# A change to a kernel

A Trainium2 kernel in raw Bass. Each change is traced through the code before it is run; then its result is given, and at the end why.

## The inputs

The reference program's inputs, by name, type and shape:

~~~text
x: float32 [32, 64, 512]
ctx_1024: float32 [32, 64, 128]
mask_SxS2_ff0: float32 [64, 64]
L0_attn_Wq_d: float32 [512, 12]
L0_attn_bq_d: float32 [12]
L0_attn_W_qk: float32 [12, 128]
L0_attn_b_qk: float32 [128]
L0_attn_Wkv_d: float32 [512, 4]
L0_attn_bkv_d: float32 [4]
L0_attn_Wv_u: float32 [4, 512]
L0_attn_bv_u: float32 [512]
L0_attn_Wo: float32 [512, 512]
L0_attn_bo: float32 [512]
L0_ffn_W_up: float32 [512, 512]
L0_ffn_gate_w: float32 [4, 512]
L0_ffn_expert_bias: float32 [4]
L0_ffn_lora_A: float32 [4, 8, 512]
L0_ffn_lora_B: float32 [4, 512, 8]
L1_attn_up_w: float32 [128, 512]
L1_attn_gate_w: float32 [128, 512]
L1_attn_local_point: float32 [128]
L1_attn_local_approx_output: float32 [512, 128]
L1_attn_fuse_weight: float32 [512, 128, 6]
L1_attn_discount_factor: float32 [6]
L1_attn_ffn_gate_w: float32 [1248, 512]
L1_attn_ffn_up_w: float32 [1248, 512]
L1_attn_ffn_down_w: float32 [512, 1248]
L1_xattn_Wq: float32 [64, 64]
L1_xattn_Wk: float32 [64, 64]
L1_xattn_Wv: float32 [64, 64]
L1_xattn_Wskip: float32 [64, 64]
L1_ffn_gate_w: float32 [512, 8]
L1_ffn_up_w: float32 [512, 1024]
L1_ffn_down_w: float32 [1024, 512]
L1_ffn_fc1_w: float32 [512, 256]
L1_ffn_fc2_w: float32 [256, 512]
L1_ffn_expert_w: float32 [256, 256]
L1_ffn_ln_gamma: float32 [512]
L1_ffn_ln_beta: float32 [512]
~~~

## The kernel

This version passes the check below. Parts that the changes do not touch are left out, as marked.

~~~python
import math
from contextlib import ExitStack
import concourse.bass as bass
from concourse import mybir
F32 = mybir.dt.float32
F16 = mybir.dt.float16
BF16 = mybir.dt.bfloat16
ALU = mybir.AluOpType
ACT = mybir.ActivationFunctionType
AX = mybir.AxisListType
NSEQ, S, D = 32, 64, 512
TOK = NSEQ * S
NT = TOK // 128
KB = D // 128
NC = 4
TC = NT // NC
# ... lines 17 to 64 left out
def wait_apart(eng, sem, value, marks):
    eng.wait_ge(sem, value)
    eng.sem_inc(marks, 1)
def norm_tile(nc, held, xn, t):
    return nc.vector.tensor_scalar(xn, held.X[:, t, :], held.mv[:, t, 0:1], held.rstd[:, t, 0:1],
# ... lines 70 to 78 left out
def rstd_chunk(nc, pool, held, c, stats, steps):
    pool.wait_ge(stats, (2 * TC + 1) * (c + 1))
    rstd_steps(nc, pool, held, slice(TC * c, TC * c + TC), steps)
def rstd_steps(nc, pool, held, tiles, steps):
    nc.gpsimd.tensor_scalar(held.ve[:, tiles], held.mv[:, tiles, 1], EPS, None, ALU.add).then_inc(held.rs_ready, 1)
# ... lines 84 to 110 left out
def update_tile(v, nc, held, c, i, ready, x_sum, scale, read, marks, credit=1):
    t = TC * c + i
    v.wait_ge(ready, t + 1)
    nc.vector.scalar_tensor_tensor(held.X[:, t, :], x_sum, 1.0 / scale, held.X[:, t, :],
                                   ALU.mult, ALU.add).then_inc(read, 1)
    stats_tile(v, nc, held, c, i, read, t + 1 + credit, marks)
def stats_tile(v, nc, held, c, i, read, read_at, marks):
    apart, stats = marks
    k = (2 * TC + 1) * c + 2 * i
    wait_apart(v, read, read_at, apart)
    nc.vector.bn_stats(held.st[:, i, :], held.X[:, TC * c + i, :]).then_inc(stats, 1)
    wait_apart(v, stats, k + 1, apart)
    nc.vector.bn_aggr(held.mvc[:, i, :], held.st[:, i, :]).then_inc(stats, 1)
    if i == TC - 1:
        v.wait_ge(stats, k + 2)
        nc.vector.tensor_scalar(held.mv[:, bass.ds(TC * c, TC), :], held.mvc[:], 1.0, None, ALU.mult).then_inc(stats, 1)
NU = 2 * TC
UH = H // 2
def soft_unit(nc, v, sems, bufs, u, slot, credit=0):
# ... lines 130 to 133 left out
    nc.vector.tensor_reduce(top[:, slot, :], scores, AX.X, ALU.max).then_inc(top_ready, 1)
# ... lines 135 to 142 left out
def transpose_unit(nc, pe, held, sems, p_t, prob, u, slot):
    exp_ready, pt_ready, t_ready = sems
    pe.wait_ge(exp_ready, u + 1)
    for b in range(2):
        pe.wait_ge(pt_ready, 2 * u + b + 1)
# ... lines 148 to 152 left out
def high_pt(nc, act, sems, pt, p_t, u, slot, credit=0):
    t_ready, v_ready, pt_high = sems
    for b in range(2):
        act.wait_ge(t_ready, 2 * u + b + 5)
        if b == 0:
            act.wait_ge(v_ready, u + 1 + credit)
        nc.scalar.activation(pt[0][:, slot, b, :], p_t[:, b, :], ACT.Copy, scale=PS).then_inc(pt_high, 1)
def low_pt(nc, v, pt_high, pt_ready, pt, p_t, u, slot):
    for b in range(2):
        v.wait_ge(pt_high, 2 * u + b + 1)
        nc.vector.scalar_tensor_tensor(pt[1][:, slot, b, :], p_t[:, b, :], PS, pt[0][:, slot, b, :],
                                       ALU.mult, ALU.subtract).then_inc(pt_ready, 1)
def stage_a(nc, held, a):
    with ExitStack() as es:
        def sb(name, shape, dt=F32):
            return es.enter_context(nc.sbuf_tensor("a_" + name, shape, dt))
        def sem(name):
            held.used_up.append(nc.alloc_semaphore("a_" + name))
            return held.used_up[-1]
        def pb(name, shape):
            return es.enter_context(nc.psum_tensor("a_" + name, shape, F32))
# ... lines 174 to 186 left out
        pt = [sb("pt_high", [128, 3, 2, D], F16), sb("pt_low", [128, 3, 2, D], F16)]
# ... lines 188 to 217 left out
        vb_clear, xn_ready, tr_ready, xt_ready, lat_ready, kf_ready, kh_ready, keys_ready, bd_ready, vt_ready, \
            vb_high, vb_ready, q_ready, q_high, q_low, s_ready, top_ready, m_ready, mx_ready, st_ready, exp_ready, \
            pt_high, pt_ready, v_ready, rec_ready, z_ready, zt_ready, zt_high, zt_low, o_ready, x_read, bn_ready, \
            stats, wc_high, wc_split, x_stats, bd_clear, bd_in, kq_clear, id_ready, pat, cast, wkq_ready, wqk_ready, wv_ready, \
            fold_ready, wvo_read, y_high, y_low, growth_ready, growth_exp, delta_ready, par_v, masks_ready, next_clear, kt_in, cd_in, next_high, next_ks, next_low, next_vb, par_a, par_b, par_c = (sem(n) for n in (
                "vb_clear", "xn_ready", "tr_ready", "xt_ready", "lat_ready", "kf_ready", "kh_ready", "keys_ready",
                "bd_ready", "vt_ready", "vb_high", "vb_ready", "q_ready", "q_high", "q_low", "s_ready", "top_ready",
                "m_ready", "mx_ready", "st_ready", "exp_ready", "pt_high", "pt_ready", "v_ready", "rec_ready",
                "z_ready", "zt_ready", "zt_high", "zt_low", "o_ready", "x_read", "bn_ready", "stats", "wc_high", "wc_split", "x_stats", "bd_clear", "bd_in",
# ... lines 227 to 229 left out
        wc_in = sem("wc_in")
        x_in = [sem(f"x_in_{q}") for q in range(NC)]
# ... lines 232 to 238 left out
        after = {N: [("P", NC - 1, 1), ("Y", NC - 1, 2)], N + 1: [("P", NC - 1, 2)]}
# ... lines 240 to 254 left out
        held.rs_steps = 4 * NC - 2
# ... lines 256 to 259 left out
        with nc.Block() as block:
            @block.sync
            def _(sp):
                def fetch(dst, src, signal):
                    sp.dma_start(dst, src).then_inc(signal, 16)
                def fetch_x(q):
                    fetch(held.X[:, TC * q:TC * q + TC, :],
# ... lines 267 to 308 left out
            def _(pool):
# ... lines 310 to 321 left out
                def rstd(c):
                    tiles = slice(TC * c, TC * c + TC)
                    pool.wait_ge(x_stats, 2 * TC * (c + 1))
                    nc.gpsimd.tensor_scalar(held.ve[:, tiles], held.mv[:, tiles, 1], EPS, None,
                                            ALU.add).then_inc(held.rs_ready, 1)
# ... lines 327 to 329 left out
                def low_p(n):
                    pool.wait_ge(pt_high, n + 1)
                    nc.gpsimd.tensor_tensor(pt[1][:, n % 3, :, :], ex[:, n % 2, :, :], pt[0][:, n % 3, :, :],
                                            ALU.subtract).then_inc(pt_ready, 1)
# ... lines 334 to 358 left out
                def rstd_next(c):
                    tiles = slice(TC * c, TC * c + TC)
                    pool.wait_ge(stats, TC * (c + 1))
                    nc.gpsimd.tensor_scalar(held.ve[:, tiles], held.mv[:, tiles, 1], EPS, None,
                                            ALU.add).then_inc(held.rs_ready, 1)
                    pool.wait_ge(held.rs_ready, 2 * NC + 2 * c + 1)
                    nc.gpsimd.tensor_tensor(held.rstd[:, tiles, 0], held.ve[:, tiles], held.mhalf[:, tiles],
                                            ALU.pow).then_inc(held.rs_ready, 1)
                halves = [(slice(64 * h, 64 * h + 64), h) for h in range(2)]
                bn, vn, cn = held.b_bd, held.b_vb, held.b_cd[:, 0, :, :]
                def next_step(m):
                    if m < 2:
                        nc.gpsimd.memset(vn[m], 0.0).then_inc(next_clear, 1)
                    elif m == 2:
                        pool.wait_ge(next_clear, 2)
                        pool.wait_ge(pt_ready, N - 12)
# ... lines 375 to 393 left out
                    elif m == 8:
                        pool.wait_ge(next_vb, 1)
                        pool.wait_ge(pt_ready, N - 2)
# ... lines 397 to 400 left out
                    else:
                        pool.wait_ge(pt_ready, N - 1)
# ... lines 403 to 409 left out
                for n in range(N):
# ... lines 411 to 417 left out
                    if n in (N - 6, N - 3):
                        rstd_next(0 if n == N - 6 else 1)
                rstd_next(2)
                pool.wait_ge(held.rs_ready, 4 * NC - 2)
            @block.vector
            def _(v):
                made = 0
                def step(ins):
                    nonlocal made
                    made += 1
                    ins.then_inc(cast, 1)
                def stats_x(c):
                    v.wait_ge(x_in[c], 16)
                    for i in range(TC):
                        nc.vector.bn_stats(xst[:, i, :], held.X[:, TC * c + i, :]).then_inc(x_stats, 1)
# ... lines 433 to 459 left out
                def values(c):
                    v.wait_ge(vt_ready, c + 1)
                    v.wait_ge(vb_clear, 4)
                    if c >= 2:
                        v.wait_ge(v_ready, 2 * TC * (c - 1))
# ... lines 465 to 468 left out
                    for h in range(2):
                        r = slice(64 * h, 64 * h + 64)
                        v.wait_ge(vb_high, 2 * c + h + 1)
                        nc.vector.tensor_tensor(vb[1][r, c % 2, :, h, 0:DL], vt[r], vb[0][r, c % 2, :, h, 0:DL],
                                                ALU.subtract).then_inc(vb_ready, 1)
# ... lines 474 to 478 left out
                def peak(n):
# ... lines 480 to 482 left out
                    nc.vector.tensor_reduce(top[:, n % 2, :], p_s[:].rearrange("p b (h k) -> p (b h) k", k=S),
                                            AX.X, ALU.max).then_inc(top_ready, 1)
                def norm_z(t):
                    c, i = t // TC, t % TC
                    sums = p_v[:, 0:2 * UH * (DL + 1)].rearrange("p (s h n) -> p s h n", s=2, n=DL + 1)
                    v.wait_ge(v_ready, 2 * t + 2)
                    nc.vector.reciprocal(rec[:], sums[:, :, :, DL]).then_inc(rec_ready, 1)
                    if c:
                        v.wait_ge(zt_ready, c)
                    v.wait_ge(rec_ready, t + 1)
                    nc.vector.tensor_tensor(z[:, i, :, :, :], sums[:, :, :, 0:DL],
                                            rec[:].rearrange("p s (h a) -> p s h a", a=1)
                                            .broadcast_to([128, 2, UH, DL]), ALU.mult).then_inc(z_ready, 1)
# ... lines 496 to 499 left out
                def update(c, i):
                    t = TC * c + i
                    v.wait_ge(o_ready, t + 1)
                    nc.vector.scalar_tensor_tensor(held.X[:, t, :], bank(("P" if c == NC - 1 else "O", c, i)), 1.0 / (AS * WS),
                                                   held.X[:, t, :], ALU.mult, ALU.add).then_inc(x_read, 1)
                def measure(c, i):
                    t = TC * c + i
                    v.wait_ge(x_read, t + 1)
                    nc.vector.bn_stats(held.st[:, i, :], held.X[:, t, :]).then_inc(bn_ready, 1)
                    v.wait_ge(bn_ready, t + 1)
                    nc.vector.bn_aggr(held.mv[:, t, :], held.st[:, i, :]).then_inc(stats, 1)
# ... lines 511 to 520 left out
                def latent_weights():
# ... lines 522 to 529 left out
                    nc.vector.tensor_scalar(held.kq_bias[:], kq_raw, held.ident[:, 96 + 2 * QL:97 + 2 * QL], AS,
                                            ALU.add, ALU.mult).then_inc(wkq_ready, 1)
                def query_weights():
                    qr = slice(96, 97 + 2 * QL)
                    step(nc.vector.tensor_scalar(wqk_s[qr, :, :], wqk_raw[qr, :, :], WS, None, ALU.mult))
                    v.wait_ge(cast, made)
# ... lines 536 to 541 left out
                    v.wait_ge(cast, made)
# ... lines 543 to 565 left out
                def split_bvo():
# ... lines 567 to 570 left out
                    v.wait_ge(cast, made)
                    nc.vector.scalar_tensor_tensor(held.bvo[:], bvo_h, held.ident[0:2, 1:2], bvo,
                                                   ALU.mult, ALU.subtract).then_inc(wvo_read, 1)
                def make_onehot():
                    v.wait_ge(par_c, 160)
                    v.wait_ge(pat, 17)
                    step(nc.vector.tensor_reduce(held.mask_b[:], sel_b, AX.X, ALU.add))
                    step(nc.vector.tensor_reduce(mask_top, mask4, AX.X, ALU.max))
                    for m in (0, 64):
                        step(nc.vector.tensor_tensor(held.onehot[:, m:m + 64], held.ident[:, 0:64], held.ident[:, 64:128],
                                                     ALU.add))
                    v.wait_ge(cast, made)
                    nc.vector.tensor_scalar(held.mask_bs[:], held.mask_b[:], AS, None, ALU.mult).then_inc(masks_ready, 1)
                    step(nc.vector.tensor_scalar(mask4, mask4, mask_top, DH ** 0.5 * XS * AS, ALU.subtract, ALU.mult))
                def make_masks():
                    v.wait_ge(cast, made)
                    step(nc.vector.tensor_copy(held.mk01[:], mask4))
                    v.wait_ge(cast, made)
                    step(nc.vector.tensor_tensor(mask_rest, mask4, held.mk01[:], ALU.subtract))
                    v.wait_ge(cast, made)
                    step(nc.vector.tensor_copy(held.mk01[64:128, :], mask_rest[64:128, :]))
                    step(nc.vector.tensor_copy(held.mk2[:], mask_rest))
                    v.wait_ge(cast, made)
# ... lines 594 to 620 left out
                def after_peak(c, j):
# ... lines 622 to 641 left out
                    if c == NC - 1:
                        for t in ((0, 1), (2, 3), (4, 5), (6,), (7,), (8,), (9,), (10, 11))[j]:
                            measure(t // TC, t % TC)
                        if j == 7:
                            update(c, 0)
                            measure(c, 0)
# ... lines 648 to 655 left out
                step(nc.vector.tensor_reduce(held.mask_a[:], sel_a, AX.X, ALU.add))
                step(nc.vector.tensor_reduce(sel_q, held.ident[:, 96 + QL:96 + 2 * QL], AX.X, ALU.add))
                step(nc.vector.tensor_reduce(held.sel_low[:], held.ident[:, 32:64], AX.X, ALU.add))
                nc.vector.tensor_copy(held.ident16[:], held.ident[:]).then_inc(id_ready, 1)
                v.wait_ge(cast, made)
                step(nc.vector.tensor_tensor(held.sel_low[:], held.sel_low[:], sel_q, ALU.add))
                step(nc.vector.tensor_scalar(not_q, sel_q, -1.0, 1.0, ALU.mult, ALU.add))
                v.wait_ge(cast, made)
# ... lines 664 to 684 left out
                for n in range(N + 2):
# ... lines 686 to 695 left out
                    if n == N + 1:
                        update(NC - 1, 1)
                        low_y(2)
                        measure(NC - 1, 1)
                update(NC - 1, 2)
                low_y(3)
                measure(NC - 1, 2)
                update(NC - 1, 3)
                measure(NC - 1, 3)
                v.wait_ge(stats, NT)
            @block.scalar
            def _(act):
# ... lines 708 to 759 left out
                def expo(n):
                    act.wait_ge(st_ready, n + 1)
                    if n >= 2:
                        act.wait_ge(pt_ready, n - 1)
                    nc.scalar.activation(ex[:, n % 2, :, :], p_st[:], ACT.Exp,
                                         scale=DL ** -0.5 / (AS * AS)).then_inc(exp_ready, 1)
                def high_p(n):
                    act.wait_ge(exp_ready, n + 1)
                    if n >= 3:
                        act.wait_ge(v_ready, n - 2)
                    nc.scalar.activation(pt[0][:, n % 3, :, :], ex[:, n % 2, :, :], ACT.Copy).then_inc(pt_high, 1)
# ... lines 771 to 822 left out
            def _(pe):
                def claim(use):
# ... lines 825 to 831 left out
                    if kind == "V":
                        pe.wait_ge(vb_ready, 2 * c + 2)
# ... lines 834 to 871 left out
                def turn_z(c):
                    pe.wait_ge(z_ready, TC * c + TC)
# ... lines 874 to 896 left out
                def turn_y(i):
                    pe.wait_ge(z_ready, TC * (NC - 1) + i + 1)
# ... lines 899 to 983 left out
                def attend(n):
                    c, i, slot = n // 8, n % 8 // 2, n % 2
                    pe.wait_ge(pt_ready, n + 1)
                    pe.wait_ge(vb_ready, 2 * c + 2)
                    if slot == 0 and n:
                        pe.wait_ge(z_ready, n // 2)
# ... lines 990 to 996 left out
                    last.then_inc(v_ready, 1)
# ... lines 998 to 1008 left out
                        latents(0, range(2, KB))
                    if use[0] == "Q" and use[2] == 1:
                        fold_bvo(range(2, 4))
                scores(0)
                keep_warm(7)
                turn_top(0)
                keep_warm(6)
                for use in second:
                    front(use)
                for n in range(N + 2):
                    if n == 7:
                        keep_warm(6)
                    if n + 1 < N:
                        scores(n + 1)
                    if n in TAIL:
                        keep_warm(TAIL[n])
                    if n >= 2:
                        attend(n - 2)
                    if n < N:
                        scores_t(n)
                        if n // 8 in (1, 2) and n % 8 in (4, 5):
                            keep_warm(2)
                        if n // 8 == NC - 1 and n % 8 == 3:
                            keep_warm(3)
                        for use in chunk_uses(n // 8, n % 8):
                            front(use)
                        keep_warm(WAITS.get(n, light(n // 8, n % 8)))
                    else:
                        for use in after[n]:
                            if use == ("P", NC - 1, 2):
                                keep_warm(5)
                            front(use)
                    if n + 1 < N:
                        turn_top(n + 1)
                    if n % 8 == 1 and n // 8 + 1 < NC and n < N:
                        latents(n // 8 + 1, range(2, KB))
                for use in final:
                    if use[0] == "P":
                        keep_warm(2)
                    front(use)
def part_b(nc, held, a, es):
    p = Part()
    if True:
        def sb(name, shape, dt=F32):
            return es.enter_context(nc.sbuf_tensor("b_" + name, shape, dt))
        def sem(name):
            return held.sems.enter_context(nc.semaphore("b_" + name))
        VC = 2 * (DH + 1)
        N = NC * NU
        xn, xt = held.d_xn, held.d_xt
        kt, bd, ks, cd, vb = held.b_kt, held.b_bd, held.b_ks, held.b_cd, held.b_vb
        top = sb("top", [128, 2, UH], BF16)
        prob = held.wf_hi[:, 0:8 * D].bitcast(F32).rearrange("p (b h k) -> p b h k", b=2, h=UH)
        pt = [w[:, 8 * D:12 * D].rearrange("p (b q n) -> p b q n", b=2, q=2) for w in (held.wf_hi, held.wf_lo)]
        rec = sb("rec", [128, 2, UH])
        o = held.wf_lo[:, 0:4 * D].bitcast(F32).rearrange("p (b k q h d) -> p b k q h d", b=2, k=KB, q=4, h=2)
        p_s, p_t, p_x, p_v = held.p_up, held.p_y[:, 0:2, :], held.p_y[:, 2, :], held.p_y[:, 3, :]
        vb_ready, xn_ready, tr_ready, hi_ready, xt_ready, bd_high, bd_ready, ks_ready, \
            s_ready, top_ready, sub_ready, exp_ready, t_ready, pt_high, pt_ready, v_ready, rec_ready, \
            z_ready, x_ready, bn_ready, stats, nm_ready = (sem(n) for n in (
                "vb_ready", "xn_ready", "tr_ready", "hi_ready",
                "xt_ready", "bd_high", "bd_ready", "ks_ready", "s_ready", "top_ready", "sub_ready", "exp_ready", "t_ready",
                "pt_high", "pt_ready", "v_ready", "rec_ready", "z_ready", "x_ready", "bn_ready", "stats", "nm_ready"))
        kt_in = [sem(f"kt_in_{b}") for b in range(2)]
        cd_in = [sem(f"cd_in_{b}") for b in range(2)]
        VB = 5
        VW = 8
        ctx_b = a["ctx"].rearrange("(b k) n -> k b n", k=S)
        rs_at = held.rs_steps = held.rs_steps + 2
        held.rs_c = rs_at
        held.rs_steps += 2 * NC
        held.b_done = v_ready, VW + N
        held.b_outputs = z_ready, N
        if True:
            def sync(sp):
                def fetch(c, i):
                    t, b = TC * c + i, i % 2
                    sp.wait_ge(bd_high, 2 * t - 2)
                    sp.wait_ge(ks_ready, 2 * t - 2)
                    for k in range(KB):
                        for g in range(2):
                            at = DH * (2 * k + g)
                            sp.dma_start(kt[64 * g:64 * g + 64, b, k, :],
                                         a["ctx_t"][at:at + DH, 128 * t:128 * t + 128]
                                         .rearrange("(a d) n -> a d n", a=1).broadcast_to([4, DH, 128])
                                         ).then_inc(kt_in[b], 16)
                    sp.wait_ge(vb_ready, VB * t + VB)
                    for h in range(2):
                        sp.dma_start(cd[64 * h:64 * h + 64, b, :, :],
                                     ctx_b[:, 2 * t:2 * t + 2, :]).then_inc(cd_in[b], 16)
                for i in range(2, TC):
                    fetch(0, i)
                for c in range(1, NC):
                    for i in range(TC):
                        fetch(c, i)
            def gpsimd(pool):
                late = slice(NT - TC, NT)
                nc.gpsimd.tensor_scalar(held.ve[:, late], held.mv[:, late, 1], EPS, None, ALU.add).then_inc(held.rs_ready, 1)
                pool.wait_ge(held.rs_ready, rs_at - 1)
                nc.gpsimd.tensor_tensor(held.rstd[:, late, 0], held.ve[:, late], held.mhalf[:, late],
                                        ALU.pow).then_inc(held.rs_ready, 1)
                pool.wait_ge(held.rs_ready, rs_at)
                nc.gpsimd.tensor_tensor(held.nmr[:], held.mv[:, :, 0], held.rstd[:, :, 0], ALU.mult).then_inc(nm_ready, 1)
                pool.wait_ge(nm_ready, 1)
                nc.gpsimd.tensor_scalar(held.nmr[:], held.nmr[:], -1.0, None, ALU.mult).then_inc(nm_ready, 1)
                pool.sem_inc(vb_ready, 3 * VB)
                pool.sem_inc(bd_ready, 5)
                def tile(c, i, fresh):
                    t, b = TC * c + i, i % 2
                    for h in range(2):
                        wait_apart(pool, vb_ready if h == 0 else bd_ready, VB * t + 2 * VB if h == 0 else 2 * t + 4,
                                   held.apart)
                        wait_apart(pool, ks_ready, 2 * t + h + 1, held.apart)
                        wait_apart(pool, bd_high, 2 * t + h + 1, held.apart)
                        nc.gpsimd.tensor_tensor(bd[1][:, h, :, 128 * i:128 * i + 128],
                                                ks.rearrange("p (k n) -> p k n", k=KB),
                                                bd[0][:, h, :, 128 * i:128 * i + 128],
                                                ALU.subtract).then_inc(bd_ready, 1)
                    made = VB * t + 2 * VB
                    if fresh:
                        wait_apart(pool, cd_in[b], 32 * (TC // 2 * c + i // 2), held.apart)
                    wait_apart(pool, bd_ready, 2 * t + 5, held.apart)
                    nc.gpsimd.tensor_scalar(cd[:, b, :, :], cd[:, b, :, :], AS, None, ALU.mult).then_inc(vb_ready, 1)
                    wait_apart(pool, vb_ready, made + 1, held.apart)
                    wait_apart(pool, v_ready, 2 * t + 2, held.apart)
                    halves = [(slice(64 * h, 64 * h + 64), h) for h in range(2)]
                    part = slice(2 * i, 2 * i + 2)
                    for r, h in halves:
                        nc.gpsimd.tensor_copy(vb[0][r, part, :, h, 0:DH],
                                              cd[r, b, :, :].rearrange("p b (g d) -> p b g d", g=G8)
                                              ).then_inc(vb_ready, 1)
                    for r, h in halves:
                        wait_apart(pool, vb_ready, made + 2 + h, held.apart)
# ... lines 1142 to 1147 stand in the diff
                def rstd_next(c):
                    tiles = slice(TC * c, TC * c + TC)
                    pool.wait_ge(stats, TC * c + TC)
                    pool.wait_ge(vb_ready, VB * (min(TC * c + 2 * TC, NT) + 2))
                    rstd_steps(nc, pool, held, tiles, held.rs_c + 2 * c)
                    pool.wait_ge(held.rs_ready, held.rs_c + 2 * c + 2)
                    nc.gpsimd.tensor_tensor(held.nmr[:, tiles], held.mv[:, tiles, 0], held.rstd[:, tiles, 0],
                                            ALU.mult).then_inc(held.nmr_ready, 1)
                    pool.wait_ge(held.nmr_ready, 2 * c + 1)
                    nc.gpsimd.tensor_scalar(held.nmr[:, tiles], held.nmr[:, tiles], -1.0, None,
                                            ALU.mult).then_inc(held.nmr_ready, 1)
                for c in range(1, NC):
                    for i in range(TC):
                        tile(c, i, True)
                    rstd_next(c - 1)
                rstd_next(NC - 1)
            def vector(v):
                def norm(t):
                    norm_tile(nc, held, xn[:, t % 2, :], t).then_inc(xn_ready, 1)
                def low_x(t):
                    tile = slice(128 * (t % TC), 128 * (t % TC) + 128)
                    v.wait_ge(hi_ready, t + 1)
                    nc.vector.scalar_tensor_tensor(xt[1][:, :, tile], p_x.rearrange("p (k n) -> p k n", k=KB),
                                                   XS, xt[0][:, :, tile], ALU.mult, ALU.subtract).then_inc(xt_ready, 1)
                def peak(n):
                    slot = n % 2
                    v.wait_ge(s_ready, n + 1)
                    if n >= 2:
                        v.wait_ge(sub_ready, n - 1)
                    nc.vector.tensor_reduce(top[:, slot, :],
                                            p_s[:, 2 * slot:2 * slot + 2, :].rearrange("p b (h k) -> p (b h) k", k=S),
                                            AX.X, ALU.max, negate=True).then_inc(top_ready, 1)
                def low_p(n):
                    low_pt(nc, v, pt_high, pt_ready, pt, p_t, n, n % 2)
                def norm_o(n):
                    slot, t = n % 2, n // 2
                    sums = p_v[:, 0:2 * KB * VC].rearrange("p (k q n) -> p k q n", k=KB, n=DH + 1)
                    v.wait_ge(v_ready, VW + n + 1)
# ... lines 1186 to 1191 stand in the diff
                        rec[:, slot, :].rearrange("p (k q a) -> p k q a", k=KB, a=1).broadcast_to([128, KB, 4, DH]),
                        ALU.mult).then_inc(z_ready, 1)
                def add(t):
                    v.wait_ge(z_ready, 2 * t + 2)
                    nc.vector.tensor_tensor(held.X[:, t, :], held.X[:, t, :],
                                            o[:, t % 2, :, :, :, :].rearrange("p k q h d -> p (k q h d)"),
                                            ALU.add).then_inc(x_ready, 1)
                def measure(t):
                    v.wait_ge(x_ready, t + 1)
                    nc.vector.bn_stats(held.st[:, t % TC, :], held.X[:, t, :]).then_inc(bn_ready, 1)
                    v.wait_ge(bn_ready, t + 1)
                    nc.vector.bn_aggr(held.mv[:, t, :], held.st[:, t % TC, :]).then_inc(stats, 1)
                norm(0)
                norm(1)
                low_x(0)
                low_x(1)
                for n in range(-2, N + 2):
                    if n >= N - 2:
                        norm_o(n - 2)
                    if 0 <= n < N:
# ... lines 1212 to 1218 stand in the diff
                        p.c.low(v, 1)
                    if n == N - 1:
                        p.c.gate(v, 0)
                    if n + 2 < N:
# ... lines 1223 to 1230 stand in the diff
                    act.wait_ge(nm_ready, 2)
                    act.wait_ge(tr_ready, t - 1)
                    nc.scalar.activation(xn[:, t % 2, :], held.X[:, t, :], ACT.Identity, bias=held.nmr[:, t:t + 1],
                                         scale=held.rstd[:, t, 0:1]).then_inc(xn_ready, 1)
                def high_x(t):
                    tile = slice(128 * (t % TC), 128 * (t % TC) + 128)
                    act.wait_ge(tr_ready, t + 1)
                    if t >= TC:
                        act.wait_ge(s_ready, 2 * (t - TC) + 2)
                    nc.scalar.activation(xt[0][:, :, tile], p_x.rearrange("p (k n) -> p k n", k=KB),
                                         ACT.Copy, scale=XS).then_inc(hi_ready, 1)
                def high_keys(t):
                    tile = slice(128 * (t % TC), 128 * (t % TC) + 128)
                    if t >= 2:
                        act.wait_ge(kt_in[t % 2], 128 * (t // 2))
                    if t >= TC:
                        act.wait_ge(s_ready, 2 * (t - TC) + 2)
                    for h in range(2):
                        nc.scalar.activation(bd[0][:, h, :, tile], kt[:, t % 2, :, :], ACT.Copy,
                                             scale=held.mask_bs[:, h:h + 1]).then_inc(bd_high, 1)
                def keys(t, h):
                    act.wait_ge(bd_ready, 2 * t + 3 + h)
                    nc.scalar.activation(ks, kt[:, t % 2, :, :].rearrange("p k n -> p (k n)"), ACT.Copy,
                                         scale=held.mask_bs[:, h:h + 1]).then_inc(ks_ready, 1)
                def expo(n):
                    slot = n % 2
                    act.wait_ge(sub_ready, n + 1)
                    if n >= 2:
                        act.wait_ge(t_ready, 2 * n - 2)
                    nc.scalar.activation(prob[:, slot, :, :],
                                         p_s[:, 2 * slot:2 * slot + 2, :].rearrange("p b (h k) -> p (b h) k", k=S),
                                         ACT.Exp, scale=DH ** -0.5 / (XS * AS)).then_inc(exp_ready, 1)
                def high_p(n):
                    if n >= 2:
                        act.wait_ge(v_ready, VW + n - 1)
                    for b in range(2):
                        act.wait_ge(t_ready, 2 * n + b + 1)
                        nc.scalar.activation(pt[0][:, n % 2, b, :], p_t[:, b, :], ACT.Copy, scale=PS).then_inc(pt_high, 1)
                act.sem_inc(bd_high, 2)
                act.sem_inc(ks_ready, 2)
                high_x(0)
                high_x(1)
                high_keys(1)
                keys(1, 0)
                high_keys(2)
                for n in range(-2, N):
                    if n in (N - 6, N - 4):
                        p.c.norm(act, (n - N + 6) // 2)
                    if n >= 0:
                        high_p(n)
                    if 0 <= n + 1 < N:
                        expo(n + 1)
                    if n == N - 2:
                        p.c.high(act, 0)
                        p.c.high(act, 1)
# ... lines 1286 to 1296 left out
            def tensor(pe):
                pe.sem_inc(v_ready, VW)
# ... lines 1299 to 1338 left out
                def turn_p(n):
                    pe.wait_ge(exp_ready, n + 1)
                    for q in range(2):
                        if n:
                            pe.wait_ge(pt_ready, 2 * n + q - 1)
# ... lines 1344 to 1348 left out
                def attend(n):
                    slot, t = n % 2, n // 2
                    pe.wait_ge(pt_ready, 2 * n + 2)
                    pe.wait_ge(vb_ready, VB * t + 3 * VB)
                    if n:
                        pe.wait_ge(z_ready, n)
# ... lines 1355 to 1362 left out
                    last.then_inc(v_ready, 1)
# ... lines 1364 to 1393 left out
def part_c(nc, held, a, es):
    def sb(name, shape, dt=F32):
        return es.enter_context(nc.sbuf_tensor("c_" + name, shape, dt))
    def sem(name):
        return held.sems.enter_context(nc.semaphore("c_" + name))
# ... lines 1399 to 1412 left out
    xn_ready, t_ready, hi_ready, xt_ready, aux_ready, gated, zp_ready, zt_ready, zh_ready, zl_ready, zc_ready, ident_ready, lora_hi, \
        lora_lo, out_ready, updated, stats = (sem(n) for n in (
            "xn_ready", "t_ready", "hi_ready", "xt_ready", "aux_ready", "gated", "zp_ready", "zt_ready", "zh_ready",
            "zl_ready", "zc_ready", "ident_ready", "lora_hi", "lora_lo", "out_ready", "updated", "stats"))
# ... lines 1417 to 1419 left out
    held.rs_d = held.rs_steps - 2 * NC
    p = Part()
    p.stats, p.updated, p.zp_ready, p.xt_ready = stats, updated, zp_ready, xt_ready
# ... lines 1423 to 1428 left out
    def gpsimd(pool, weights):
        for c in range(NC):
# ... lines 1431 to 1433 left out
            rstd_chunk(nc, pool, held, c, stats, held.rs_d + 2 * c)
# ... lines 1435 to 1439 left out
    def gate(v, t):
        k = 4 * t
        v.wait_ge(aux_ready, t + 1)
        nc.vector.scalar_tensor_tensor(logit[:], p_aux(t)[:, 0:EX4], 1.0 / (XS * WS), held.ebias[:],
                                       ALU.mult, ALU.add).then_inc(gated, 1)
        v.wait_ge(gated, k + 1)
        nc.vector.tensor_reduce(top[:, 0:1], logit[:], AX.X, ALU.max).then_inc(gated, 1)
# ... lines 1447 to 1450 left out
        nc.vector.tensor_reduce(top[:, 1:2], pick[:], AX.X, ALU.max).then_inc(gated, 1)
# ... lines 1452 to 1459 left out
    def update(v, t):
        v.wait_ge(out_ready, t + 1)
        nc.vector.scalar_tensor_tensor(held.X[:, t, :], p_out(t), 1.0 / (XS * WS), held.X[:, t, :],
                                       ALU.mult, ALU.add).then_inc(updated, 1)
    def measure(v, t):
        stats_tile(v, nc, held, t // TC, t % TC, updated, t + 1, (held.apart, stats))
    def vector(v, norm_next, low_next):
# ... lines 1467 to 1470 left out
        for t in range(NT):
# ... lines 1472 to 1480 left out
            if t:
                measure(v, t - 1)
# ... lines 1483 to 1489 left out
        measure(v, NT - 1)
    def norm(act, t):
# ... lines 1492 to 1494 left out
        nc.scalar.activation(xn[:, t % 2, :], held.X[:, t, :], ACT.Identity, bias=held.nmr[:, t:t + 1],
# ... lines 1496 to 1594 left out
def part_d(nc, held, a, es, c_part):
    if True:
        def sb(name, shape, dt=F32):
            return es.enter_context(nc.sbuf_tensor(name, shape, dt))
        def sem(name):
            return held.sems.enter_context(nc.semaphore("d_" + name))
# ... lines 1601 to 1605 left out
        xn_ready, t_ready, hi_ready, xt_ready, up_ready, terms_in, sg_ready, keep_ready, val_ready, \
            hh_ready, h_ready, down_done, y_ready, y_read, stats = (sem(n) for n in (
                "xn_ready", "t_ready", "hi_ready", "xt_ready", "up_ready", "terms_in", "sg_ready",
                "keep_ready", "val_ready", "hh_ready", "h_ready", "down_done", "y_ready", "y_read", "stats"))
# ... lines 1610 to 1614 left out
        wd_high, wd_split, wf_split, wd_scaled = sem("wd_high"), sem("wd_split"), sem("wf_split"), sem("wd_scaled")
        wf_in = [sem(f"wf_in_{b}") for b in range(2)]
# ... lines 1617 to 1622 left out
        if True:
# ... lines 1624 to 1655 left out
            def gpsimd(pool):
                e = d.e
                for q in range(NP_F):
                    part = slice(PF * q, PF * q + PF)
                    pool.wait_ge(h_ready, DND + G6 + 2 + q if q < 5 else 2 * DND + G6 + 2 + q - 5)
                    split_piece(nc, pool, raw[:, q % 2, 0:PF], held.wf_hi[:, part], held.wf_lo[:, part],
                                wf_in[q % 2], 16 * (q // 2) + 16, wf_split, 3 * q, held.apart)
                pool.wait_ge(wf_split, 3 * NP_F)
                for c in range(NC - 1):
                    rstd_chunk(nc, pool, held, c, stats, held.rs_e + 2 * c)
            def gpsimd_last(pool):
                rstd_chunk(nc, pool, held, NC - 1, stats, held.rs_e + 2 * NC - 2)
            def vector(v):
# ... lines 1669 to 1726 left out
                def update_one(c, i):
                    update_tile(v, nc, held, c, i, y_ready, p_y[:, i, :], HS * WS, y_read, (held.apart, stats))
# ... lines 1729 to 1746 left out
                def add(i):
                    t = NT - TC + i
                    v.wait_ge(y_ready, t + 1)
                    nc.vector.scalar_tensor_tensor(held.X[:, t, :], p_y[:, i, :], 1.0 / (HS * WS), held.X[:, t, :],
                                                   ALU.mult, ALU.add).then_inc(y_read, 1)
                def measure(i):
                    stats_tile(v, nc, held, NC - 1, i, y_read, NT - TC + i + 2, (held.apart, stats))
                e.soft(v, 0)
                add(0)
                add(1)
                e.soft(v, 1)
                e.total(v, 0)
                add(2)
                add(3)
                measure(0)
                e.total(v, 1)
                for i in range(1, TC):
                    measure(i)
# ... lines 1765 to 1894 left out
def part_e(nc, held, a, es):
# ... lines 1896 to 1898 left out
    def sb(name, shape, dt=F32):
        return es.enter_context(nc.sbuf_tensor("e_" + name, shape, dt))
    def sem(name):
        return held.sems.enter_context(nc.semaphore("e_" + name))
# ... lines 1903 to 1922 left out
    clear, w_in, wkq_ready, wkq_in, m_ready, keys_ready, xn_ready, s_ready, top_ready, exp_ready, \
        vt_ready, den_ready, prob_ready, t_ready, pt_ready, o_ready, o_read, stats, w2_in, w2_ready, w2_copy, \
        w2_split = (sem(n) for n in (
            "clear", "w_in", "wkq_ready", "wkq_in", "m_ready", "keys_ready", "xn_ready", "s_ready", "top_ready",
            "exp_ready", "vt_ready", "den_ready", "prob_ready", "t_ready", "pt_ready", "o_ready",
            "o_read", "stats", "w2_in", "w2_ready", "w2_copy", "w2_split"))
    ctx_in = [sem(f"ctx_in_{b}") for b in range(4)]
    ctx_d = a["ctx"].rearrange("(t p) n -> p t n", p=128)
    halves = [slice(64 * s, 64 * s + 64) for s in range(2)]
    held.rs_e = held.rs_steps
# ... lines 1933 to 1957 left out
    def gpsimd(pool, last_rstd):
        for t in range(NT):
# ... lines 1960 to 1973 left out
            if t % TC == 0 and t >= 2 * TC:
                rstd_chunk(nc, pool, held, t // TC - 2, stats, held.rs_f + 2 * (t // TC - 2))
        for c in range(NC - 2, NC):
            rstd_chunk(nc, pool, held, c, stats, held.rs_f + 2 * c)
# ... lines 1978 to 1982 left out
    def soft(v, t):
# ... lines 1984 to 1987 left out
        nc.vector.tensor_reduce(top[:, b, :], score_banks(t).rearrange("p (j m) -> p j m", j=NJ), AX.X,
# ... lines 1989 to 1993 left out
    def update(v, t):
        v.wait_ge(o_ready, t + 1)
        nc.vector.tensor_tensor(held.X[:, t, :], p_o, held.X[:, t, :], ALU.add).then_inc(o_read, 1)
        stats_tile(v, nc, held, t // TC, t % TC, o_read, t + 1, (held.apart, stats))
# ... lines 1998 to 2050 left out
    def values(act, t):
# ... lines 2052 to 2054 left out
        nc.scalar.activation(pt[:, t % 2, :, :], held.p_y[:, 0:2, :], ACT.Copy).then_inc(pt_ready, 1)
# ... lines 2056 to 2098 left out
    def transposes(pe, t):
# ... lines 2100 to 2102 left out
        else:
            pe.wait_ge(pt_ready, t)
# ... lines 2105 to 2109 left out
    def output(pe, t):
# ... lines 2111 to 2113 left out
        pe.wait_ge(pt_ready, t + 1)
# ... lines 2115 to 2130 left out
    e.norm, e.soft, e.total, e.update, e.scores, e.fold_values, e.values, e.output, e.transposes = \
# ... lines 2132 to 2134 left out
def part_f(nc, held, a, out, es, e):
    if True:
        def sb(name, shape, dt=F32):
            return es.enter_context(nc.sbuf_tensor("f_" + name, shape, dt))
        def sem(name):
            return held.sems.enter_context(nc.semaphore("f_" + name))
# ... lines 2141 to 2154 left out
        xn_ready, t_ready, hi_ready, xt_ready, logit_ready, route_ready, \
            lat_ready, lat_hi, lat_lo, r_ready, r_read, up_ready, relu_ready, sq_ready, hh_ready, h_ready, \
            down_done, y_ready, y_read, y_steps, yrs_ready, normed, scaled, final, final_v, weighed, based = (sem(n) for n in (
# ... lines 2158 to 2161 left out
        stored = [sem(f"stored_{b}") for b in range(2)]
# ... lines 2163 to 2165 left out
        held.rs_f = held.rs_steps
        held.rs_steps += 2 * NC
        f = Part()
        if True:
# ... lines 2170 to 2182 left out
            def gpsimd(pool):
                for b in range(2):
                    pool.sem_inc(stored[b], 16)
                def finish(c):
                    wait_apart(pool, y_steps, 2 * TC * c + 2 * TC, held.apart)
                    nc.gpsimd.tensor_scalar(yve[:], ymv[:, :, 1], EPS, None, ALU.add).then_inc(yrs_ready, 1)
                    wait_apart(pool, yrs_ready, 2 * c + 1, held.apart)
                    nc.gpsimd.tensor_tensor(yrs[:], yve[:], held.mhalf[:, 0:TC], ALU.pow).then_inc(yrs_ready, 1)
                    for i in range(TC):
                        t = TC * c + i
                        wait_apart(pool, normed, t + 1, held.apart)
                        nc.gpsimd.tensor_tensor(y[:, i, :], y[:, i, :], held.gam[:], ALU.mult).then_inc(scaled, 1)
                        wait_apart(pool, scaled, 2 * t + 1, held.apart)
                        nc.gpsimd.tensor_tensor(y[:, i, :], y[:, i, :], held.bet[:], ALU.add).then_inc(scaled, 1)
                        wait_apart(pool, scaled, 2 * t + 2, held.apart)
                        nc.gpsimd.tensor_tensor(y[:, i, :], y[:, i, :], held.X[:, t, :], ALU.add).then_inc(final, 1)
# ... lines 2199 to 2201 left out
                for t in range(NT - TC, NT):
                    nc.gpsimd.tensor_tensor(held.X[:, t, :], held.X[:, t, :], held.bet[:], ALU.add).then_inc(based, 1)
                def root(pair):
                    tiles = slice(2 * pair, 2 * pair + 2)
                    pool.wait_ge(y_steps, 2 * (NT - TC) + 4 * pair + 4)
                    nc.gpsimd.tensor_scalar(yve[:, tiles], ymv[:, tiles, 1], EPS, None, ALU.add).then_inc(yrs_ready, 1)
# ... lines 2208 to 2212 left out
                for i in range(LP):
                    t = NT - TC + i
                    pool.wait_ge(normed, t + 1)
                    nc.gpsimd.tensor_tensor(y[:, i, :], y[:, i, :], held.X[:, t, :], ALU.add).then_inc(final, 1)
# ... lines 2217 to 2224 left out
            def vector(v):
# ... lines 2226 to 2237 left out
                def front(c):
                    wait_apart(v, logit_ready, c + 1, held.apart)
# ... lines 2240 to 2242 left out
                    nc.vector.tensor_tensor(route[:], top8[:, :, 0], top8[:, :, 1], ALU.add).then_inc(route_ready, 1)
# ... lines 2244 to 2260 left out
                def add_routed(c, tiles=range(TC)):
                    for i in tiles:
# ... lines 2263 to 2266 left out
                        nc.vector.scalar_tensor_tensor(y[:, i, :], p_y[:, i, :], 1.0 / (FS * WS), routed[:, i, :],
                                                       ALU.mult, ALU.add).then_inc(y_read, 1)
                def norm_out(c):
                    for i in range(TC):
                        wait_apart(v, y_read, TC * c + i + 2, held.apart)
                        nc.vector.bn_stats(yst[:, i, :], y[:, i, :]).then_inc(y_steps, 1)
                    for i in range(TC):
                        wait_apart(v, y_steps, 2 * TC * c + TC + i, held.apart)
# ... lines 2275 to 2317 left out
                for i in range(LP, TC):
                    v.wait_ge(weighed, i + 1)
                    nc.vector.scalar_tensor_tensor(y[:, i, :], y[:, i, :], yrs[:, i:i + 1], held.X[:, NT - TC + i, :],
                                                   ALU.mult, ALU.add).then_inc(final_v, 1)
# ... lines 2322 to 2451 left out
def share_buffers(nc, held, es):
    def sb(name, shape, dt=F32):
        return es.enter_context(nc.sbuf_tensor(name, shape, dt))
# ... lines 2455 to 2461 left out
    held.d_xn, held.d_xt, held.d_hid, held.d_sg, held.d_hf, held.d_term = xn, xt, hid, sg, hf, term
def stages_bcdef(nc, held, a, out):
    with ExitStack() as es:
        held.p_up = es.enter_context(nc.psum_tensor("p_up", [128, 4, D], F32))
        held.p_y = es.enter_context(nc.psum_tensor("p_y", [128, TC, D], F32))
        held.nmr = es.enter_context(nc.sbuf_tensor("nmr", [128, NT], F32))
        held.nmr_ready = held.sems.enter_context(nc.semaphore("nmr_ready"))
# ... lines 2469 to 2510 left out
def build(nc, a, out):
    held = Held()
    with ExitStack() as es:
        def sb(name, shape, dt=F32):
            return es.enter_context(nc.sbuf_tensor(name, shape, dt))
        held.sems = es
        held.used_up = []
        held.apart = es.enter_context(nc.semaphore("apart"))
        held.rs_ready = es.enter_context(nc.semaphore("rs_ready"))
        held.rs_steps = 0
        held.X = sb("X", [128, NT, D])
        held.mv = sb("mv", [128, NT, 2])
        held.st = sb("st", [128, TC, 6])
        held.mvc = sb("mvc", [128, TC, 2])
        held.ve = sb("ve", [128, NT])
        held.rstd = sb("rstd", [128, NT, 1])
        held.mhalf = sb("mhalf", [128, NT])
        held.ident = sb("ident", [128, 128])
        held.ones = sb("ones", [128, 128])
        held.onehot = sb("onehot", [128, 128], BF16)
        held.ident16 = sb("ident16", [128, 128], BF16)
        held.mask_a = sb("mask_a", [96, 8])
        held.mask_b = sb("mask_b", [128, 2])
        held.mask_bs = sb("mask_bs", [128, 2])
        held.mk01 = sb("mk01", [128, S], BF16)
        held.mk2 = sb("mk2", [128, S], BF16)
        held.nlp = sb("nlp", [128, 1])
        held.growth = sb("growth", [128, G6])
        held.gam = sb("gam", [128, D])
        held.bet = sb("bet", [128, D])
        held.ebias = sb("ebias", [128, EX4])
        held.rank = sb("rank", [128, EX4])
        held.wd_hi = sb("wd_hi", [128, DW], F16)
        held.wd_lo = sb("wd_lo", [128, DW], F16)
# ... lines 2545 to 2550 left out
        held.b_bd = [views["bd_" + n].rearrange("p (h k t) -> p h k t", h=2, k=KB) for n in ("high", "low")]
        held.b_vb = [views["vb_" + n].rearrange("p (b g h d) -> p b g h d", b=2 * TC, g=G8, h=2) for n in ("high", "low")]
        held.b_kt = views["kt"].bitcast(F32).rearrange("p (b k n) -> p b k n", b=2, k=KB)
        held.b_ks = views["ks"].bitcast(F32)
        held.b_cd = views["cd"].bitcast(F32).rearrange("p (a b n) -> p a b n", a=2, b=2)
        held.wd_raw = sb("wd_raw", [128, 2, PD])
        held.wd_in = [es.enter_context(nc.semaphore(f"wd_in_{b}")) for b in range(2)]
        held.wc_hi, held.wc_lo = (held.wd_hi[:, DW - n * CW:DW - n * CW + CW] for n in (2, 1))
        held.lora_raw = held.wd_hi[:, DW - 2 * CW - 2 * D:DW - 2 * CW].bitcast(F32)
        held.lora = held.wd_hi[:, DW - 2 * CW - 3 * D:DW - 2 * CW - 2 * D]
        if True:
            with ExitStack() as first:
                def sf(name, shape, dt=F32):
                    return first.enter_context(nc.sbuf_tensor(name, shape, dt))
# ... lines 2565 to 2573 left out
        held.wf_hi = sb("wf_hi", [128, FW], F16)
        held.wf_lo = sb("wf_lo", [128, FW], F16)
# ... lines 2576 to 2623 left out
~~~

## The check

Each version is built for the chip and then run in the instruction-level simulator with its race detector on. The run must end, and the outputs must be finite and agree with the reference within bounds. A version can fail by a data race, a semaphore race, a deadlock, NaN or inf, wrong values, a read of memory that it has not written, or a refusal by the build. The simulator fills memory that was never written with NaN and refuses most reads of bytes that still belong to an earlier tile.

## Change 1, to the kernel above

~~~diff
--- before.py
+++ after.py
@@ -1142,6 +1142,14 @@
                         nc.gpsimd.tensor_tensor(vb[1][r, part, :, h, 0:DH],
                                                 cd[r, b, :, :].rearrange("p b (g d) -> p b g d", g=G8),
                                                 vb[0][r, part, :, h, 0:DH], ALU.subtract).then_inc(vb_ready, 1)
+                    if t >= TC:
+                        add(t - TC, made + VB)
+                def add(t, values_done):
+                    pool.wait_ge(vb_ready, values_done)
+                    wait_apart(pool, z_ready, 2 * t + 2, held.apart)
+                    nc.gpsimd.tensor_tensor(held.X[:, t, :], held.X[:, t, :],
+                                            o[:, t % 2, :, :, :, :].rearrange("p k q h d -> p (k q h d)"),
+                                            ALU.add).then_inc(x_ready, 1)
                 tile(0, 1, False)
                 for i in range(2, TC):
                     tile(0, i, True)
@@ -1186,6 +1194,8 @@
                     nc.vector.reciprocal(rec[:, slot, :].rearrange("p (k q) -> p k q", k=KB),
                                          sums[:, :, :, DH]).then_inc(rec_ready, 1)
                     v.wait_ge(rec_ready, n + 1)
+                    if t >= 2:
+                        v.wait_ge(x_ready, t - 1)
                     nc.vector.tensor_tensor(
                         o[:, t % 2, :, 2 * slot:2 * slot + 2, :, :].rearrange("p k q h d -> p k (q h) d"),
                         sums[:, :, :, 0:DH],
@@ -1212,7 +1222,7 @@
                         low_p(n)
                     if 2 <= n < N - 2:
                         norm_o(n - 2)
-                    if n >= 2 and n % 2:
+                    if n % 2 and n // 2 - 1 >= NT - TC:
                         add(n // 2 - 1)
                     if n == N - 2:
                         p.c.low(v, 0)
@@ -1223,8 +1233,9 @@
                         peak(n + 2)
                     if n >= 0 and n % 2 == 0 and n // 2 + 2 < NT:
                         low_x(n // 2 + 2)
-                    if n >= 4 and n % 2 == 0:
-                        measure(n // 2 - 2)
+                    if n >= 6 and n % 2 == 0:
+                        measure(n // 2 - 3)
+                measure(NT - 2)
                 measure(NT - 1)
             def scalar(act):
                 def norm(t):
~~~

### Trace

1. Hunks in order.
 - Hunk 1 (pool): `tile` ends with `add(t - TC, made + VB)` for t >= TC. The new `add` reads `held.X[:, t, :]` and `o[:, t % 2]`, writes X, waits `vb_ready` and `z_ready`, and increments `x_ready`.
 - Hunk 2 (vector, `norm_o`): a new wait `x_ready, t - 1` for t >= 2, before the write of `o[:, t % 2]`.
 - Hunk 3 (vector loop): `add(n // 2 - 1)` remains only for tile indices >= NT - TC.
 - Hunk 4 (vector loop): `measure` lags one tile more, starting at n = 6, with an extra `measure(NT - 2)` after the loop.

2. Constants: NT = 16, TC = 4, NU = 8, N = 32. Pool tiles run t = 1..15, and additions follow t = 4..15, so the pool adds tiles 0..11. Vector additions need odd n with n // 2 - 1 >= 12: n = 27, 29, 31, 33 give tiles 12, 13, 14, 15. Each tile is added once, and the final `x_ready` is 16. Measures: n = 6..32 even give tiles 0..13, then 14 and 15. Coverage is complete.

3. Does `vb_ready, values_done` count correctly? The pool starts with `pool.sem_inc(vb_ready, 3 * VB)`, 15. Tile 1 has made = 15 and adds one scale, two copies and two subtractions: 20 = made + VB. Tile 4 has made = 30 and ends at 35; tile 15 has made = 85 and ends at 90. The wait matches the pool's own five increments. It closes at `made = VB * t + 2 * VB`.

4. Are the pool operands legal? `held.X` is an SBUF tensor and `o` is a float32 view of `held.wf_lo`. Neither is PSUM, so the Trainium skill's rule that GPSIMD cannot reach PSUM is kept ("GPSIMD Engine Reference"). Shapes are [128, 512] on both sides: k, q, h, d cover D. The name `o` is defined in `part_b` before use, and `x_ready` is in its list. `add` is defined before the first call of `tile` that runs it.

5. Are the bytes of `o` ready for the pool? `add(0)` waits `z_ready` 2, which is `norm_o(0)` and `norm_o(1)` complete. `add(11)` waits 24, `norm_o(23)`. `z_ready` is incremented only by `norm_o` in the printed lines. The read after write closes at `wait_apart(pool, z_ready, 2 * t + 2, held.apart)`.

6. Can the new waits make a circle? Take `norm_o(4)` at vector n = 6: it waits `x_ready` 1, so pool tile 4. Tile 4 needs `v_ready` 10, which is 8 plus units 0 and 1; it needs keys of tile 4 from the scalar queue. The setup does `keys(1, 0)` and `high_keys(2)` before the scalar loop, but the placement inside the loop is left out. Scores of unit 8 need those keys, and `peak(8)` stands after `norm_o(4)` in vector trip 6; `low_p(6)` stands before it. Nothing printed makes tile 4 wait for `norm_o(4)`. Its add needs only `z_ready` 2, from trip 3.

7. A second possible circle is through the later `measure`. After tile 7 the pool runs `rstd_next(0)`, waiting `stats` 4, that is `measure(3)`. That now stands in vector trip 12, after `low_x(8)`; before it was in trip 10. Tile 8 on the pool starts only afterwards. `low_x(8)` waits `hi_ready` 9 from `high_x(8)`, and `keys(8, 1)` waits `bd_ready` 20, the first half of tile 8. If the scalar queue issued `keys(8, 1)` ahead of `high_x(8)`, this would close a circle. The deciding lines (1286 to 1296) are left out. It remains a possible hang, not a finding.

8. Is `o` protected against overwriting? Previously `norm_o` and `add` were both on the vector queue. Now `norm_o(2t)` waits `x_ready` t - 1, meaning tiles 0..t-2 added. For t = 2 the value is 1, `add(0)`; for t = 6 it is 5, `add(4)`. While only the pool increments, the count names one instruction. This holds up to t = 12: `norm_o(24)` at n = 26 and `norm_o(25)` at n = 27 wait for 11, which is `add(10)` by the pool.

9. What happens where the incrementing engine changes? Trip n = 27 runs `norm_o(25)`, then the vector `add(12)`. Its only wait is `v.wait_ge(z_ready, 2 * t + 2)`, 26, met by the vector's own norm_o. It then does `.then_inc(x_ready, 1)`. The last pool count observed was 11. The pool's `add(11)` may still be pending, and `x_ready` reaches 12 either from pool `add(11)` or from vector `add(12)`.

10. Does something else order `add(11)` before `add(12)`? `add(11)` follows the whole of tile 15 on the pool: `cd_in`, `bd_ready` and its five `vb_ready` steps. Vector trip 27 has needed `peak(28)` from trip 26, which belongs to tile 14. Even the second half of the keys of tile 15 is first needed by `peak(30)`, in trip 28 after `norm_o(26)`. `attend(30)` needs `vb_ready` 90, but those increments come before `add(11)` on the pool and say nothing of its completion. Neither printed vector waits nor those of the scalar high parts rest on `add(11)`. The two increments are unordered.

11. Which waits read the ambiguous count? `norm_o(26)` at n = 28 has t = 13 and waits `x_ready` 12. With pool additions 0..10 and vector `add(12)` the value is already 12. It then writes `o[:, 1]`, which `add(11)` on the pool may still have to read for tile 11. Likewise `measure(11)` at n = 28 waits 12 and reads `held.X[:, 11, :]`, which the pool may be updating. The intended producer is `add(11)`, but a different increment can meet both waits. The semaphore ambiguity is the cause; the data race on `o` and X is its consequence.

12. Remaining places: `measure(12)` at n = 30 waits 13, a mixed count again. `rstd_next(2)` waits `stats` 12, whose increments are all by the vector. After a race-free handover the total of 16 would release everything, so the totals give no hang. X reads by the scalar `norm(t)` precede the scores from which `z_ready` for t follows, so the pool write to X is behind them.

13. Weighing: the mixed increments of `x_ready` by pool and vector have no ordering on any schedule, and `wait_ge(x_ready, 12)` can be met by either. This is certain from printed lines. The circle of step 7 would be met earlier in the run but depends on unseen order. The overwrite of `o[:, 1]` is a data race that follows from the same wait. The forecast is a semaphore race on `x_ready` around tiles 11 and 12.

Verdict before the run: it fails with a semaphore race (chance of passing: 6 in 100).

### Result

The version failed with a data race.

~~~text
RaceCondition: Single-core race (core 0)
WRITE(wf_lo) without proper synchronization with prior op READ(wf_lo) which is Pool instruction #214, but this WRITE is only synchronized with Pool instructions through #207.
Prior Instruction I-4360 :  PL TensorTensor out=[dt.float32@X_set+5632:[[8192, 128], [1, 512]]] in=[dt.float32@X_set+5632:[[8192, 128], [1, 512]], dt.float32@wf_lo_set+512:[[4624, 128], [1, 512]]] op=AluOpType.add  update:S[b_x_ready]++1
Current Instruction I-5116 : DVE TensorTensor wait:S[b_x_ready]>=12 out=[dt.float32@wf_lo_set+512:[[4624, 128], [128, 4], [1, 64]]] in=[dt.float32@p_y_set+1536:[[2048, 128], [17, 16], [1, 16]], dt.float32@b_rec_set:[[32, 128], [1, 16], [0, 16]]] op=AluOpType.mult  update:S[b_z_ready]++1
~~~

## Trying a fix

Steps 9 to 11 found it: DVE `b_x_ready>=12` is met by vector `add(12)`, leaving Pool #214, `add(11)`, unordered before the `wf_lo` write. The vector add must await the pool's twelve counts before adding its own; this also mends `measure(11)`.

~~~diff
--- before.py
+++ after.py
@@ -1203,4 +1203,5 @@
                         ALU.mult).then_inc(z_ready, 1)
                 def add(t):
+                    v.wait_ge(x_ready, t)
                     v.wait_ge(z_ready, 2 * t + 2)
                     nc.vector.tensor_tensor(held.X[:, t, :], held.X[:, t, :],
~~~

Before `add(12)` only the pool increments `x_ready`, so 12 names `add(11)`; every vector increment then follows it. The new risk is a hang: trip 27 now waits for pool tile 15 before `peak(29)`. Tile 15 needs `v_ready` 32, which is `attend(23)`, and scalar keys whose place is left out. Likely they come before `expo(29)`, so a pass is expected. Chance of passing: 83 in 100.

The patched version passed the check.

The pass confirms the added wait and shows that the hang over tile 15, whose scalar keys the forecast placed by a guess at left-out lines, does not occur. The patch cures the fault but orders more than the data needs: `add(12)` touches none of tile 11's bytes, yet trip 27 now waits for pool `add(11)`. The word "must" before the run is too strong: in `norm_o(26)` a wait for 13, the pool's twelve and the vector's one, would also order `add(11)` before the write and leave `add(12)` free (not run). The patched version was not run on a chip.

## Why change 1 failed

Where each increment adds 1, as here, a count names the increments it stands for only if every other increment is ordered after the wait or after those increments. After the change, 12 could be eleven pool additions and one by the vector.

Before the change, every printed `x_ready` increment in `part_b` came from the vector in tile order, and `measure(11)` waited for 12 in trip 26, ahead of the next write of `o[:, 1]` in trip 28.

A chip could be harmed too when the pool lags (not run): the Trainium skill ("Trainium Architecture — The Big Picture") says that engines run in parallel and order only through semaphores. Values of tile 13 could then be added to tile 11 of X.

The trace in hindsight. Steps 8 to 11 reached the real pair. The slip is in step 13, which turned "The semaphore ambiguity is the cause" of step 11 into a forecast of a semaphore race. That the checker reports the cause before the unordered access was assumed, not checked. The first instruction that needs count 12, the multiply in `norm_o(26)`, itself writes the bytes that `add(11)` reads, so a data race could be reported at that same instruction. The unordered increments of step 13 are real all the same: the pool's twelfth is ordered neither after that wait nor after the vector's increment. Step 13 is too wide, though, in saying that the mixed increments have no ordering: the wait for 11 in `norm_o(25)` puts the pool's first eleven before the vector's first, so only the twelfth is unordered.

Step 7 left open a circle through `rstd_next(0)`. The failing run already reached the pool's `add(11)`, which is issued after `rstd_next(0)` and `rstd_next(1)`, so that hang did not occur. The patched version leaves those calls where they were, and it ran to its end.

To carry over. When a change splits one operation between two engines but keeps one counting semaphore, check from the handover on whether a wait can be met by the other engine's increment in place of one that it stands for. If that waiting instruction also overwrites what the late engine reads, or touches what it writes, expect a data race to be a candidate for the first report.
